# A change to a kernel

A Trainium2 kernel in raw Bass. Each change is traced through the code before it is run; then its result is given, and at the end why.

## The kernel

This version passes the check below. Parts that the changes do not touch are left out, as marked.

~~~python
import numpy as np
from contextlib import ExitStack
from dataclasses import dataclass
import concourse.bass as bass
from concourse import mybir
F32 = mybir.dt.float32
I32 = mybir.dt.int32
U32 = mybir.dt.uint32
ALU = mybir.AluOpType
ACT = mybir.ActivationFunctionType
AX = mybir.AxisListType
P = 128
BATCH, SEQ, DIM = 4, 1024, 256
TOKENS = BATCH * SEQ
KCH = DIM // P
EXPERTS, INNER, TOPK = 8, 512, 2
TILES = TOKENS // P
ICH = INNER // P
LN_EPS = 1e-5
SLOTS = TOKENS * TOPK // P + EXPERTS - 1
PAIRS = SLOTS // 2
# ... lines 22 to 28 stand in the diff
XW = DIM + 4
# ... lines 30 to 37 stand in the diff
RANK = 32
EPS = 1e-6
CT = 16
SUB = 2 * CT
UN = 16
PT = CT * UN
PASSES = SEQ // PT
# ... lines 45 to 47 left out
LOW, PAIR = 3, 2
# ... lines 49 to 54 left out
def clear(nc, sems):
# ... lines 56 to 59 left out
    with nc.Block() as block:
        @block.sync
        def _(sp):
# ... lines 63 to 65 left out
        def _(act):
# ... lines 67 to 69 left out
        def _(dve):
# ... lines 71 to 90 left out
    link(dve.scalar_tensor_tensor(out=tmp[:, :], in0=tmp[:, :], scalar=-0.5, in1=var[:, :], op0=ALU.mult, op1=ALU.mult))
    link(dve.scalar_tensor_tensor(out=root[:, :], in0=tmp[:, :], scalar=1.5, in1=root[:, :], op0=ALU.add, op1=ALU.mult))
class Counting:
    def __init__(self, lasting, s_own):
        self.ones, self.row, self.s_own, self.links = lasting["ones"], lasting["row"], s_own, 0
        k = 64
        self.LT = self.row[:, 0:k]
        self.EXPERT, self.FIRST = (self.row[:, k + EXPERTS * i:k + EXPERTS * (i + 1)] for i in range(2))
        k += 2 * EXPERTS
        self.STEPS, self.COUNT = self.row[:, k:k + TOKENS // P], self.row[:, k + TOKENS // P:]
    def link(self, dve, ins):
        self.links += 1
        ins.then_inc(self.s_own, 1)
        dve.wait_ge(self.s_own, self.links)
class Routing(Counting):
    def __init__(self, table, lasting, sb, sem, banks, rw, ident, rows, slot_u):
        super().__init__(lasting, sem("r_own"))
        self.rw, self.ident, self.lower = rw, ident, lasting["lower"]
        self.next, self.token = table.next, table.token
        self.rows, self.slot_u = rows, slot_u
        self.stats, self.xt = sb("stats", [P, GT, 6]), [sb(f"xt{i}", [P, KCH, P]) for i in range(2)]
# ... lines 112 to 118 left out
        self.p_t, self.p_g, self.p_c = banks
        (self.s_stat, self.s_var, self.s_ln, self.s_std, self.s_xn, self.s_tr, self.s_xt, self.s_gate, self.s_sub, self.s_exp,
         self.s_both, self.s_cnt, self.s_rows) = (
            sem("r_" + n) for n in "stat var ln std xn tr xt gate sub exp both cnt rows".split())
# ... lines 123 to 127 left out
    def load(sp, lasting, cst, s_cst):
        for n in ("lower", "ones", "row", "part"):
            sp.dma_start(lasting[n][:, :], cst[n]).then_inc(s_cst, 16)
# ... lines 131 to 134 left out
    def stats_vector(self, dve, x, i):
        dve.bn_stats(self.stats[:, i, :], x[:, i, :]).then_inc(self.s_stat, 1)
    def moments_vector(self, dve, g):
        r = self
        def link(ins):
            r.link(dve, ins)
        dve.wait_ge(r.s_stat, GT * (g + 1))
        dve.tensor_tensor(r.mean[:, :], r.stats[:, :, 1], r.stats[:, :, 4], ALU.add)
        dve.tensor_tensor(r.dm[:, :], r.stats[:, :, 1], r.stats[:, :, 4], ALU.subtract)
        link(dve.tensor_tensor(r.var[:, :], r.stats[:, :, 2], r.stats[:, :, 5], ALU.add))
        dve.tensor_tensor(r.dm[:, :], r.dm[:, :], r.dm[:, :], ALU.mult)
        dve.tensor_scalar(r.mean[:, :], r.mean[:, :], 0.5, None, ALU.mult)
        link(dve.tensor_scalar(r.var[:, :], r.var[:, :], 1.0 / DIM, LN_EPS, ALU.mult, ALU.add))
        dve.scalar_tensor_tensor(out=r.var[:, :], in0=r.dm[:, :], scalar=0.25, in1=r.var[:, :],
                                 op0=ALU.mult, op1=ALU.add).then_inc(r.s_var, 1)
# ... lines 150 to 158 left out
    def row_vector(self, dve, g, x, i):
        r, b = self, g % len(self.rows)
        dve.tensor_scalar(r.rows[b][:, i, 0:DIM], x[:, i, :], r.mean[:, i:i + 1], r.rstd[:, i:i + 1],
                          ALU.subtract, ALU.mult).then_inc(r.s_xn, 1)
    def logits_vector(self, dve, g):
        r = self
        logits = r.p_g[g].rearrange("p (i e) -> p i e", e=EXPERTS)
# ... lines 166 to 181 left out
        def link(ins):
            r.link(dve, ins)
# ... lines 184 to 190 left out
        def link(ins):
            r.link(dve, ins)
# ... lines 193 to 204 left out
        def link(ins):
            r.link(dve, ins)
# ... lines 207 to 216 left out
        def link(ins):
            r.link(dve, ins)
# ... lines 219 to 228 left out
        def link(ins):
            r.link(dve, ins)
        dve.wait_ge(r.s_cnt, 2 * (g + 1))
        before = r.p_c[g][0].rearrange("p (i e) -> p i e", e=EXPERTS)
# ... lines 233 to 240 left out
    def place_vector(self, dve, g):
        r, b = self, g % len(self.rows)
        def link(ins):
            r.link(dve, ins)
# ... lines 245 to 247 left out
        dve.tensor_copy(r.slot_u[b][:, :, :], r.slot_f[:, :, :]).then_inc(r.s_rows, 1)
    def std_scalar(self, act, g):
        act.wait_ge(self.s_var, g + 1)
        act.activation(self.rstd[:, :], self.var[:, :], ACT.Ln).then_inc(self.s_ln, 1)
        act.wait_ge(self.s_ln, g + 1)
        act.activation(self.rstd[:, :], self.rstd[:, :], ACT.Exp, scale=-0.5).then_inc(self.s_std, 1)
# ... lines 254 to 286 left out
    def late_turn_tensor(self, pe, g, q):
        r, b, n = self, g % len(self.rows), GT * g + 2 * q
        pe.wait_ge(r.s_xn, n + 2)
        pe.wait_ge(r.s_xt, n)
        for i in range(2):
            for k in range(KCH):
                t = pe.transpose(r.late[:, i * DIM + k * P:i * DIM + (k + 1) * P], r.rows[b][:, 2 * q + i, k * P:(k + 1) * P], r.ident[:, :])
            t.then_inc(r.s_tr, 1)
    def late_turn_scalar(self, act, g, q):
        r, n = self, GT * g + 2 * q
        act.wait_ge(r.s_tr, n + 2)
        act.wait_ge(r.s_gate, n)
        for i in range(2):
            act.copy(r.xt[i][:, :, :].rearrange("p k t -> p (k t)"), r.late[:, i * DIM:(i + 1) * DIM]).then_inc(r.s_xt, 1)
    def late_gate_tensor(self, pe, g, q):
        r, n = self, GT * g + 2 * q
        pe.wait_ge(r.s_xt, n + 2)
        for i in range(2):
            for k in range(KCH):
                t = pe.matmul(r.p_g[g][:, (2 * q + i) * EXPERTS:(2 * q + i + 1) * EXPERTS], r.xt[i][:, k, :], r.rw[:, k, :], start=(k == 0), stop=(k == KCH - 1))
            t.then_inc(r.s_gate, 1)
    def count_tensor(self, pe, g):
        r = self
        pe.wait_ge(r.s_both, g + 1)
        if g > 0:
            pe.wait_ge(r.s_rows, g)
        flat = r.both[:, :, :].rearrange("p i e -> p (i e)")
        pe.matmul(r.p_c[g][0], r.lower[:, :], flat, start=True, stop=True).then_inc(r.s_cnt, 1)
        pe.matmul(r.p_c[g][1], r.ones[:, :], flat, start=True, stop=True).then_inc(r.s_cnt, 1)
def scatter(pool, rows, slot_u, xs, s_scat, tiles=range(GT)):
    for i in tiles:
# ... lines 318 to 324 stand in the diff
        self.next, self.token, self.used = sb("next", [P, EXPERTS]), sb("token", [P, GT]), sb("used", [P, EXPERTS + 1])
        self.s_tab, self.s_tail = sem("t_tab"), sem("t_tail")
    def room(self, sb, sem):
        self.need = sb("need", [P, EXPERTS, TOKENS // P])
        self.cnt, self.ntile, self.tend, self.free, self.step = (sb(n, [P, EXPERTS]) for n in ("cnt", "ntile", "tend", "free", "step"))
        self.done, self.tile_f = sb("done", [P, SLOTS, EXPERTS]), sb("tile_f", [P, SLOTS])
        self.s_zero = sem("t_zero")
    def empty(self, pool, rows, part):
        pool.memset(rows[:, :], 0.0).then_inc(self.s_zero, 1)
        pool.wait_ge(self.s_zero, 1)
        pool.tensor_scalar(rows[:, DIM:DIM + 1], part, float(TOKENS), None, ALU.add)
        pool.memset(rows[:, XW - 1:XW], -1.0).then_inc(self.s_zero, 1)
# ... lines 337 to 344 left out
    def entries_vector(self, dve, link, r, a, b):
        t = self
        big, count, done = [P, b - a, EXPERTS], r.COUNT[:, a:b], t.done[:, a:b, :]
        link(dve.tensor_tensor(done, count.unsqueeze(2).to_broadcast(big), t.tend[:, :].unsqueeze(1).to_broadcast(big), ALU.is_ge))
        link(dve.tensor_reduce(t.tab_f[:, a:b], done, AX.X, ALU.add))
        dve.tensor_scalar(t.tab_f[:, a:b], t.tab_f[:, a:b], float(EXPERTS - 1), None, ALU.min)
        link(dve.tensor_tensor(done, done, t.free[:, :].unsqueeze(1).to_broadcast(big), ALU.mult))
        link(dve.tensor_reduce(t.tile_f[:, a:b], done, AX.X, ALU.add))
        link(dve.tensor_tensor(t.tile_f[:, a:b], t.tile_f[:, a:b], count, ALU.add))
    def full_vector(self, dve, r):
        t = self
        def link(ins):
            r.link(dve, ins)
        t.count_vector(dve, link, r, P - 1)
        link(dve.tensor_tensor_scan(t.tend[:, :], r.ones[:, 0:EXPERTS], t.ntile[:, :], 0.0, ALU.mult, ALU.add))
# ... lines 360 to 370 stand in the diff
            r.link(dve, ins)
# ... lines 372 to 378 stand in the diff
    def rest_entries_vector(self, dve, r):
# ... lines 380 to 390 stand in the diff
            sp.wait_ge(self.s_tail, 1)
        row = sp.value_load(self.tail[0:1, e:e + 1], min_val=0, max_val=XS_SPARE - P)
        sp.dma_start(xs[bass.ds(row, P), :], empty[:, :]).then_inc(s, 16)
def spare_rows(eng, empty, xs, s):
    for m in range(SPARE_TILES):
        eng.dma_start(xs[XS_SPARE + m * P:XS_SPARE + (m + 1) * P, :], empty[:, :]).then_inc(s, 16)
def ffn_first(nc, tag, x_in, x1, a, xs, pool_sems):
    with ExitStack() as ctx:
        sems = []
        def sb(name, shape, dt=F32):
            return ctx.enter_context(nc.sbuf_tensor(f"{tag}_{name}", shape, dt))
        def sem(name):
            sems.append(ctx.enter_context(nc.semaphore(f"{tag}_{name}")))
            return sems[-1]
# ... lines 405 to 419 stand in the diff
            for g in range(GROUPS):
                for b in range(BATCH):
                    sp.dma_start(x[g][:, 2 * b:2 * b + 2, :], x_in[b * SEQ + g * PT:b * SEQ + (g + 1) * PT, :].rearrange("(i p) d -> p i d", p=P)).then_inc(s_x[g], 16)
                if g == 0:
                    sp.dma_start(ident[:, :], a["ident"]).then_inc(s_cst, 16)
                    sp.dma_start(rw[:, :, :], a["rwt"]).then_inc(s_cst, 16)
                    Routing.load(sp, lasting, a, s_cst)
            for g in range(GROUPS):
                sp.wait_ge(s_x[g], 16 * BATCH)
                for b in range(BATCH):
# ... lines 430 to 469 stand in the diff
            for g in range(LEAD):
# ... lines 471 to 479 stand in the diff
        sems = []
        def sb(name, shape, dt=F32):
            return ctx.enter_context(nc.sbuf_tensor(f"{tag}_{name}", shape, dt))
        def sem(name):
            sems.append(ctx.enter_context(nc.semaphore(f"{tag}_{name}")))
            return sems[-1]
        psum = [ctx.enter_context(nc.psum_tensor(f"{tag}_bank{i}", [P, 512], F32)) for i in range(8)]
        ident, rw, s_copy = sb("ident", [P, P]), sb("rw", [P, KCH, EXPERTS]), sem("copy")
        s_id, s_cst, s_x, s_init = sem("id"), sem("cst"), sem("x"), sem("init")
        x, empty = sb("x", [P, GT, DIM]), sb("empty", [P, XW])
        lasting = Routing.lasting(sb, a)
        table.room(sb, sem)
        r = Routing(table, lasting, sb, sem, (psum[0:2], [late_gate(psum)], [late_counts(psum)]), rw, ident,
                    [sb("rows", [P, GT, XW])], [sb("slot_u", [P, TOPK, GT], U32)])
        def first_sync(sp):
            wts.load(sp, a, range(1))
            sp.dma_start(ident[:, :], a["ident"]).then_inc(s_id, 16)
        def next_sync(sp, load):
            sp.wait_ge(wts.s, 32)
# ... lines 499 to 505 stand in the diff
            for m in range(AHEAD, AHEAD + 2):
                load(m, m % 2)
        def first_scalar(act):
            act.preload_act_table_set("silu_and_others")
        def first_tensor(pe):
            pe.wait_ge(s_id, 16)
        def first_gpsimd(pool):
            pool.wait_ge(s_cst, 16 * 5)
            table.empty(pool, empty, lasting["part"][:, 0:1])
            pool.wait_ge(s_x, 16 * BATCH)
        def copy_out(sp):
            for g in range(GROUPS):
                rows = slice(g * TOKENS // GROUPS, (g + 1) * TOKENS // GROUPS)
                sp.dma_start(out[rows, :].rearrange("(p i) d -> p (i d)", p=P),
                             x2[rows, :].rearrange("(p i) d -> p (i d)", p=P)).then_inc(s_copy, 16)
# ... lines 521 to 528 stand in the diff
def late_counts(psum):
    return psum[7][:, P:P + GT * EXPERTS], psum[7][:, 2 * P:2 * P + GT * EXPERTS]
@dataclass
class Front:
    sync: object
    next_sync: object
    vector: object
    scalar: object
    tensor: object
    gpsimd: object
@dataclass
class Late:
    r: object
    g: int
    x: object
    s_x: object
    s_cst: object
    constants: int
    s_init: object
# ... lines 548 to 553 stand in the diff
        self.s = sem("w")
    def load(self, sp, a, which):
        for e in which:
            if e > 0:
                sp.wait_ge(self.s, 32 * e)
            sp.dma_start(self.w1[:, e * 2048:(e + 1) * 2048].rearrange("p (k f) -> p k f", k=KCH), a["w1t"][e]).then_inc(self.s, 16)
# ... lines 560 to 572 stand in the diff
    place = [sb(f"place{i}", [P, 1], U32) for i in range(2)]
    first, weight, place_f = ([sb(f"{n}{i}", [P, 1]) for i in range(2)] for n in ("first", "weight", "place_f"))
    s_out = [pool_sems["out0"], pool_sems["out1"]]
    w1, w2 = wts.w1, wts.w2
# ... lines 577 to 583 stand in the diff
    s_g, s_u, s_silu, s_act = sem("g"), sem("u"), sem("silu"), sem("act")
    s_now = [sem("gate_now"), sem("up_now")]
    s_y, s_ys, s_go = sem("y"), sem("ys"), sem("go")
# ... lines 587 to 593 stand in the diff
        else:
            eng.wait_ge(s_in[b], 16 * j + (16 - 8 * ahead))
    def fetch(eng, copy, m, b, half):
        e = eng.value_load(table.expert[0:1, bass.ds(m, 1)], min_val=0, max_val=EXPERTS - 1)
        eng.wait_ge(wts.s, e * 32 + 32)
        src = w1[:, :].rearrange("p (e k s f) -> p e k s f", e=EXPERTS, k=KCH, s=2)[:, bass.ds(e, 1), :, half, :]
        copy(half_now[half][b][:, :, :], src.rearrange("p e k f -> p (e k) f")).then_inc(s_now[half], 1)
    with nc.Block() as block:
        @block.sync
        def _(sp):
            def load(m, b):
                if not early(m, ahead):
# ... lines 606 to 612 stand in the diff
            for b in range(2):
# ... lines 614 to 629 stand in the diff
            if finish is not None:
                for b in range(2):
                    sp.wait_ge(s_out[b], 16 * (PAIRS + 1 - b))
                finish(sp)
        @block.tensor
        def _(pe):
# ... lines 636 to 664 left out
            def expert(m):
                return pe.value_load(table.expert[0:1, bass.ds(m, 1)], min_val=0, max_val=EXPERTS - 1)
            def step(j, b, last=False):
                m = 2 * j + b
                lead = isinstance(m, int) and m == 0
                if not last:
                    turn_rows(m + 1, j + (b == 1), 1 - b)
                up(m, b, 0)
                up(m, b, 1)
# ... lines 674 to 700 stand in the diff
            down(SLOTS - 1, 0, expert(SLOTS - 1))
# ... lines 702 to 714 stand in the diff
            def step(m, b, last=False):
                act.wait_ge(s_xT, m + 1)
                if not early(m):
                    act.wait_ge(s_u, m - 1)
                act.copy(rowsT[b][:, :], p_x).then_inc(s_xTs, 1)
                if isinstance(m, int):
                    route(m)
                act.wait_ge(s_g, m + 1)
                if not early(m):
                    act.wait_ge(s_y, m - 1)
                act.activation(inner[b][:, :], p_g[b][:, :], ACT.Silu).then_inc(s_silu, 1)
                if not last:
                    fetch(act, act.copy, m + 1, 1 - b, 0)
# ... lines 728 to 740 stand in the diff
        @block.vector
        def _(dve):
            def meta(m, j, b):
                arrived(dve, m, j, b)
                row = tile(m, b)
                if not early(m):
                    dve.wait_ge(s_ys, m - 1)
                dve.tensor_tensor(first[b][:, :], row[:, DIM + 3:DIM + 4], table.tab_f[:, bass.ds(m, 1)], ALU.is_equal).then_inc(s_first, 1)
# ... lines 749 to 760 left out
            def step(m, j, b, last=False):
                dve.wait_ge(s_silu, m + 1)
                dve.wait_ge(s_u, m + 1)
                dve.tensor_tensor(inner[b][:, :], inner[b][:, :], p_u[b][:, :], ALU.mult).then_inc(s_act, 1)
                if not last:
                    fetch(dve, dve.tensor_copy, m + 1, 1 - b, 1)
                if not (isinstance(m, int) and m == 0):
                    weigh(m - 1, j if b == 1 else j - 1, 1 - b)
# ... lines 769 to 815 stand in the diff
            weigh(SLOTS - 1, PAIRS, 0)
        @block.gpsimd
        def _(pool):
            def step(m, j, b):
                pool.wait_ge(s_ys, m + 1)
                if not (isinstance(m, int) and m == 0):
                    pool.wait_ge(s_out[1 - b], 16 * j if b == 0 else 16 * j + 16)
# ... lines 823 to 836 stand in the diff
            for b in range(2):
                pool.wait_ge(s_out[b], 16 * (PAIRS + 1 - b))
def attn_constants():
# ... lines 840 to 852 left out
def attn(nc, x1, x2, xs, w, f_scr, table, pool_sems):
    cst = w
    with ExitStack() as ctx:
        def last(name, shape, dt=F32):
            return ctx.enter_context(nc.sbuf_tensor(f"at_{name}", shape, dt))
        kept = []
        psum = [ctx.enter_context(nc.psum_tensor(f"at_bank{i}", [P, 512], F32)) for i in range(2)]
# ... lines 860 to 866 left out
        ident, headsum, headcol = last("ident", [P, P]), last("headsum", [P, P]), last("headcol", [P, HD])
# ... lines 868 to 880 left out
        for n in ("w", "init", "stat", "in0", "in1"):
            kept.append(ctx.enter_context(nc.semaphore(f"at_{n}")))
        s_w, s_init, s_stat, *s_x = kept
        begin = ctx.enter_context(ExitStack())
        first_rows = {n: begin.enter_context(nc.sbuf_tensor(f"begin_{n}", [P, BATCH * PT // P, DIM], F32)) for n in ("xa", "ya")}
        first_rows["stats"] = begin.enter_context(nc.sbuf_tensor("begin_stats", [P, BATCH * PT // P, 6], F32))
        with nc.Block() as block:
            @block.sync
            def _(sp):
                for b in range(BATCH):
                    sp.dma_start(first_rows["xa"][:, 2 * b:2 * b + 2, :], token_rows(x1, b * SEQ, PT // P)).then_inc(s_x[b // 2], 16)
# ... lines 892 to 902 left out
            def _(dve):
                dve.memset(epsk[:, :], EPS)
                dve.memset(eps4[:, :], 4 * EPS)
                dve.memset(mask[:, :], 1.0).then_inc(s_init, 1)
                dve.wait_ge(s_init, 1)
# ... lines 908 to 910 left out
                xa, stats = first_rows["xa"], first_rows["stats"]
                for h in range(2):
                    dve.wait_ge(s_x[h], 16 * BATCH // 2)
                    for i in range(h * BATCH * PT // P // 2, (h + 1) * BATCH * PT // P // 2):
                        dve.bn_stats(stats[:, i, :], xa[:, i, :]).then_inc(s_stat, 1)
# ... lines 916 to 920 left out
        def emission(tag):
            scope, sems = ExitStack(), []
            def sb(name, shape, dt=F32, at=scope):
                return at.enter_context(nc.sbuf_tensor(f"{tag}_{name}", shape, dt))
            def sem(name):
                sems.append(scope.enter_context(nc.semaphore(f"{tag}_{name}")))
                return sems[-1]
            return scope, sb, sem, sems
        def routing(sb, sem, banks):
            return Routing(table, lasting, sb, sem, banks, rw, ident, [kept_rows], [kept_slots])
# ... lines 931 to 934 left out
        def rows(sb, z, b, begins):
# ... lines 936 to 938 left out
                b["stats"] = sb("stats", [P, BATCH * PT // P, 6], at=z)
# ... lines 940 to 949 left out
        scope, sb, sem, sems = emission("begin")
# ... lines 951 to 961 left out
def between(nc, sb, sem, psum, prev, nxt, env, z, routing):
    (x2, xs, wq, wk, wo, wcat, wrank, ident, headsum, epsk, eps4, k, q, kb, gt, xT, fg, lf, table, pool_sems) = (
        env[n] for n in ("x2 xs wq wk wo wcat wrank ident headsum epsk eps4 k q kb gt xT fg lf table pool_sems").split())
    o, xr, xa, ya, stats = (z[n] for n in ("o", "xr", "xa", "ya", "stats"))
# ... lines 966 to 970 left out
    def rows(t, n, b, first=0):
        return t[bass.ds(first + b * SEQ + n * PT, PT), :].rearrange("(i p) d -> p i d", p=P)
    with ExitStack() as scope:
# ... lines 974 to 990 left out
        with nc.Block() as block:
            @block.sync
            def _(sp):
# ... lines 994 to 1002 left out
            def _(pool):
# ... lines 1004 to 1014 left out
            def _(pe):
# ... lines 1016 to 1078 left out
            def _(act):
# ... lines 1080 to 1149 left out
            def _(dve):
                n = [0]
                def link(ins):
                    n[0] += 1
                    ins.then_inc(s_dve, 1)
                    dve.wait_ge(s_dve, n[0])
# ... lines 1156 to 1210 left out
def decays_and_triangles(nc, sb, sem, psum, s, env, last=False):
# ... lines 1212 to 1214 left out
    with ExitStack() as outer:
# ... lines 1216 to 1226 left out
        with ExitStack() as scope:
# ... lines 1228 to 1236 left out
            kf, late = tb("kf", [P, PT]), tb("late", [P, 2, PT // 2])
            prod = [tb(f"prod{i}", [P, UN * FE]) for i in range(2)]
            if last:
                env["table"].room(tb, sem)
# ... lines 1241 to 1269 left out
            with nc.Block() as block:
# ... lines 1271 to 1422 left out
                def _(pe):
# ... lines 1424 to 1458 left out
                def _(sp):
# ... lines 1460 to 1467 left out
def pass_rows(t, n, b, first=0):
    return t[bass.ds(first + b * SEQ + n * PT, PT), :].rearrange("(i p) d -> p i d", p=P)
def invert(nc, scope, sb, sem, psum, s, env, a_sb, a_top, tk, s_tk, regroup):
    ident, ta, mask, xT, fg, wv, wrank, v, gt = (env[n] for n in "ident ta mask xT fg wv wrank v gt".split())
    def tb(name, shape):
        return sb(name, shape, at=scope)
# ... lines 1474 to 1480 left out
    KEYS, GROUPS = 4 * LOW, 6 * LOW
# ... lines 1482 to 1508 left out
        return bass.AP(tensor=tk, offset=first, ap=[[HQ * FE, P]] + inner)
    def inverse(eng):
        n = [0]
        def step(ins):
            n[0] += 1
            ins.then_inc(s_inv, 1)
            if n[0] > 1:
                eng.wait_ge(s_inv, n[0] - 1)
        for size, m in enumerate(SIZES):
# ... lines 1518 to 1546 left out
            def xmult(kk):
                rows = m - kk
                out = blk(tm, m, m, 0, m) if kk == 0 else pv[kk % 3][:, :, 0:rows, :]
                return eng.tensor_tensor(out, blk(tm, m + kk, rows, m + kk, m, di=0), z[:, :, kk:kk + 1, :].to_broadcast([P, blocks, rows, m]), ALU.mult)
            def xadd(kk):
                rows = m - kk
# ... lines 1553 to 1557 left out
    with nc.Block() as block:
        @block.sync
        def _(sp):
            regroup(sp, CHAINS - 1)
        @block.gpsimd
        def _(pool):
            scatter(pool, env["kept_rows"], env["kept_slots"], env["xs"], env["pool_sems"]["scat"])
            pool.wait_ge(env["pool_sems"]["scat"], (s + 1) * (16 * TOPK * GT))
        @block.tensor
        def _(pe):
# ... lines 1568 to 1601 left out
        def _(act):
            def zeros(shape):
                return bass.AP(tensor=mask, offset=0, ap=[[UN * GS, P]] + [[0, n] for n in shape])
            def rest():
# ... lines 1606 to 1655 left out
        def _(dve):
# ... lines 1657 to 1665 left out
def scan(nc, sb, sem, psum, s, env, z, nxt):
    k, q, kb, v, eg, ek, ta, S = (env[n] for n in "k q kb v eg ek ta S".split())
    o, xa, stats, s_pre, s_nxt = (z[n] for n in ("o", "xa", "stats", "pre", "nxt"))
# ... lines 1669 to 1672 left out
    with ExitStack() as scope:
# ... lines 1674 to 1690 left out
        with nc.Block() as block:
            @block.sync
            def _(sp):
# ... lines 1694 to 1701 left out
            def _(pool):
# ... lines 1703 to 1726 left out
            def _(pe):
# ... lines 1728 to 1762 left out
            def _(act):
# ... lines 1764 to 1771 left out
                def step(u, b, first, last):
                    for f in range(2):
                        act.wait_ge(s_u[f], u + 1)
                        if not (isinstance(u, int) and u == 0):
                            act.wait_ge(s_d[f], u)
                        act.copy(U[f][:, :, :].rearrange("p c v -> p (c v)"), b_u[f]).then_inc(s_U[f], 1)
                    for f in range(2):
                        act.wait_ge(s_dS[f], u + 1)
                        act.copy(o[:, HC * f:HC * f + HC, bass.ds(u * CT, CT)], b_p[f][:, :, SUB:KQ]).then_inc(s_O[f], 1)
                    if not last:
                        stage(u + 2, b, False)
# ... lines 1783 to 1792 left out
            def _(dve):
# ... lines 1794 to 1796 left out
                def step(u, b, last, row=None):
                    for f in range(2):
# ... lines 1799 to 1807 left out
                        dve.tensor_tensor(D[f][:, :, :], S[:, ch, :], eg[:, ch, bass.ds(u * GS + CT, 1)].to_broadcast([P, HC, HD]), ALU.mult).then_inc(s_dec[f], 1)
                    if not last:
                        turn(u + 1, 1 - b)
                    if row is not None:
                        dve.bn_stats(stats[:, bass.ds(row, 1), :].rearrange("p a s -> p (a s)"),
                                     xa[:, bass.ds(row, 1), :].rearrange("p a d -> p (a d)")).then_inc(s_stat, 1)
# ... lines 1814 to 1826 left out
                with dve.Fori(1, STAT // 2) as j:
                    for b in range(2):
                        step(2 * j + b, b, False)
                if nxt is not None:
                    dve.wait_ge(s_nxt, 16 * BATCH)
                with dve.Fori(STAT // 2, (STAT + NT) // 2) as j:
                    for b in range(2):
                        step(2 * j + b, b, False, 2 * j + b - STAT if nxt is not None else None)
                step(UN - 2, 0, False)
                step(UN - 1, 1, True)
# ... lines 1837 to 1843 stand in the diff
    with ExitStack() as ctx:
        pool_sems = [pool_dma_semaphores(nc, ctx, tag) for tag in ("pool1", "pool2")]
        x1, x2 = scratch("x1", [SUM_ROWS, DIM]), scratch("x2", [SUM_ROWS, DIM])
        xs = scratch("xs", [XS_ROWS + TOPK * GT * P, XW])
# ... lines 1848 to 1854 stand in the diff
    def chunks(w):
        return w.reshape(KCH, P, -1).transpose(1, 0, 2)
    w = {n: i["L0_attn_" + n] for n in "Wq Wk Wv Wf1 Wf2 Wbeta Wog1 Wog2 norm_w Wo".split()}
    return {
        "x": i["L0_attn_x"].reshape(TOKENS, DIM),
# ... lines 1860 to 1880 left out
~~~

## The check

Each version is built for the chip and then run in the instruction-level simulator with its race detector on. The run must end, and the outputs must be finite and agree with the reference within bounds. A version can fail by a data race, a semaphore race, a deadlock, NaN or inf, wrong values, a read of memory that it has not written, or a refusal by the build. The simulator fills memory that was never written with NaN and refuses most reads of bytes that still belong to an earlier tile. The race detector takes semaphore waits and drains, with what follows from them, as order. Queue order serves between TensorE's matmuls and transposes, except in the row-tile case below; on another engine it does not order a compute instruction's write after an earlier compute instruction's read, whatever the distance. It also counts as data races, when nothing orders them, two engines on one PSUM bank and 32-partition quadrant, reads included; two matmuls from different row tiles of one tiling mode into one bank and quadrant; and two Pool instructions in which different Q7 cores both read or both write the same 16 partitions, the cores being counted from each operand's start partition. A wait on an engine's compute instruction covers its earlier compute instructions. Most reads of SBUF or PSUM bytes last written under another tensor's name are refused, padding included.

## Change 1, to the kernel above

~~~diff
--- before.py
+++ after.py
@@ -22,7 +22,7 @@
 assert SLOTS == 2 * PAIRS + 1
 SPARE_TILES = EXPERTS - 1
 AHEAD = 10
-FULL = 32
+READY = 4
 ROOM = TOKENS + P
 XS_SPARE = EXPERTS * ROOM
 XS_ROWS = XS_SPARE + SPARE_TILES * P
@@ -30,8 +30,7 @@
 SUM_ROWS = TOKENS + P
 GROUPS = 4
 GT = TOKENS // P // GROUPS
-LEAD = GROUPS - 1
-assert FULL % 2 == 0 and FULL * P <= LEAD * (TOKENS // GROUPS) * TOPK - EXPERTS * (P - 1)
+LEAD, CHOSEN = 2, GROUPS - 1
 HEADS, HD = 8, 32
 HQ = P // HD
 CHAINS = (HEADS // HQ) * BATCH
@@ -318,7 +317,8 @@
         for c in range(TOPK):
             pool.indirect_dma_start(xs, bass.IndirectOffsetOnAxis(ap=slot_u[:, c, i:i + 1], axis=0), rows[:, i, :], None).then_inc(s_scat, 16)
 class Table:
-    def __init__(self, sb, sem):
+    def __init__(self, sb, sem, groups):
+        self.full = (groups * (TOKENS // GROUPS) * TOPK - EXPERTS * (P - 1)) // (2 * P) * 2
         self.tab_f = sb("tab_f", [P, SLOTS])
         self.expert, self.tile = sb("tab_e", [1, SLOTS], I32), sb("tab_t", [1, SLOTS], I32)
         self.tail = sb("tail", [1, EXPERTS], I32)
@@ -360,11 +360,11 @@
         dve.tensor_scalar(t.free[:, :], t.ntile[:, :], -1.0, float(ROOM // P), ALU.mult, ALU.add)
         dve.memset(t.used[:, EXPERTS:EXPERTS + 1], 0.0)
         link(dve.tensor_tensor(t.step[:, :], t.tend[:, :], t.ntile[:, :], ALU.subtract))
-        link(dve.tensor_scalar(t.step[:, :], t.step[:, :], float(FULL), None, ALU.min))
-        link(dve.scalar_tensor_tensor(out=t.used[:, 0:EXPERTS], in0=t.tend[:, :], scalar=float(FULL), in1=t.step[:, :], op0=ALU.min, op1=ALU.subtract))
-        t.entries_vector(dve, link, r, 0, FULL)
-        dve.tensor_copy(t.expert[:, 0:FULL], t.tab_f[0:1, 0:FULL]).then_inc(t.s_tab, 1)
-        dve.tensor_copy(t.tile[:, 0:FULL], t.tile_f[0:1, 0:FULL]).then_inc(t.s_tab, 1)
+        link(dve.tensor_scalar(t.step[:, :], t.step[:, :], float(t.full), None, ALU.min))
+        link(dve.scalar_tensor_tensor(out=t.used[:, 0:EXPERTS], in0=t.tend[:, :], scalar=float(t.full), in1=t.step[:, :], op0=ALU.min, op1=ALU.subtract))
+        t.entries_vector(dve, link, r, 0, t.full)
+        dve.tensor_copy(t.expert[:, 0:t.full], t.tab_f[0:1, 0:t.full]).then_inc(t.s_tab, 1)
+        dve.tensor_copy(t.tile[:, 0:t.full], t.tile_f[0:1, 0:t.full]).then_inc(t.s_tab, 1)
     def rest_vector(self, dve, r):
         t = self
         def link(ins):
@@ -372,7 +372,7 @@
         dve.tensor_copy(t.tail[:, :], t.next[0:1, :]).then_inc(t.s_tail, 1)
         t.count_vector(dve, link, r, 0)
         link(dve.tensor_tensor(t.ntile[:, :], t.ntile[:, :], t.used[:, 0:EXPERTS], ALU.subtract))
-        link(dve.tensor_tensor_scan(t.tend[:, :], r.ones[:, 0:EXPERTS], t.ntile[:, :], float(FULL), ALU.mult, ALU.add))
+        link(dve.tensor_tensor_scan(t.tend[:, :], r.ones[:, 0:EXPERTS], t.ntile[:, :], float(t.full), ALU.mult, ALU.add))
         link(dve.tensor_tensor(t.step[:, :], t.used[:, 1:EXPERTS + 1], t.used[:, 0:EXPERTS], ALU.subtract))
         link(dve.tensor_tensor(t.step[:, :], t.step[:, :], t.ntile[:, :], ALU.subtract))
         link(dve.tensor_scalar(t.free[:, :], t.step[:, :], float(ROOM // P), None, ALU.add))
@@ -380,11 +380,11 @@
         t = self
         def link(ins):
             r.link(dve, ins)
-        t.entries_vector(dve, link, r, FULL, SLOTS)
-        dve.tensor_copy(t.expert[:, FULL:SLOTS], t.tab_f[0:1, FULL:SLOTS]).then_inc(t.s_tab, 1)
-        rest = t.tile_f[0:1, FULL:SLOTS]
-        link(dve.tensor_scalar(rest, rest, t.used[0:1, 0:1], float(FULL), ALU.add, ALU.subtract))
-        dve.tensor_copy(t.tile[:, FULL:SLOTS], rest).then_inc(t.s_tab, 1)
+        t.entries_vector(dve, link, r, t.full, SLOTS)
+        dve.tensor_copy(t.expert[:, t.full:SLOTS], t.tab_f[0:1, t.full:SLOTS]).then_inc(t.s_tab, 1)
+        rest = t.tile_f[0:1, t.full:SLOTS]
+        link(dve.tensor_scalar(rest, rest, t.used[0:1, 0:1], float(t.full), ALU.add, ALU.subtract))
+        dve.tensor_copy(t.tile[:, t.full:SLOTS], rest).then_inc(t.s_tab, 1)
     def tail_rows(self, sp, e, empty, xs, s):
         if e == 0:
             sp.wait_ge(self.s_zero, 2)
@@ -405,15 +405,15 @@
         psum = [ctx.enter_context(nc.psum_tensor(f"{tag}_bank{i}", [P, 512], F32)) for i in range(8)]
         ident, rw = sb("ident", [P, P]), sb("rw", [P, KCH, EXPERTS])
         wts = Weights(sb, sem)
-        table = Table(sb, sem)
+        table = Table(sb, sem, LEAD)
         s_cst, s_init, s_copy = sem("cst"), sem("init"), sem("copy")
         s_x = [sem(f"x{g}") for g in range(GROUPS)]
         x = [sb(f"x{i}", [P, GT, DIM]) for i in range(GROUPS)]
         empty = sb("empty", [P, XW])
         lasting = Routing.lasting(sb, a)
         table.room(sb, sem)
-        p_g = [psum[2 + g % 2][:, 0:GT * EXPERTS] for g in range(LEAD)] + [late_gate(psum)]
-        p_c = [(psum[4][:, 0:GT * EXPERTS], psum[5][:, 0:GT * EXPERTS])] * LEAD + [late_counts(psum)]
+        p_g = [psum[2 + g % 2][:, 0:GT * EXPERTS] for g in range(CHOSEN)] + [late_gate(psum)]
+        p_c = [(psum[4][:, 0:GT * EXPERTS], psum[5][:, 0:GT * EXPERTS])] * CHOSEN + [late_counts(psum)]
         r = Routing(table, lasting, sb, sem, (psum[0:2], p_g, p_c), rw, ident, [sb(f"rows{i}", [P, GT, XW]) for i in range(GROUPS)],
                     [sb(f"slot_u{i}", [P, TOPK, GT], U32) for i in range(GROUPS)])
         def first_sync(sp):
@@ -430,40 +430,47 @@
                     sp.dma_start(token_rows(x1, b * SEQ + g * PT, PT // P), x[g][:, 2 * b:2 * b + 2, :]).then_inc(s_copy, 16)
             sp.wait_ge(table.s_zero, 2)
             spare_rows(sp, empty, xs, s_init)
-            wts.load(sp, a, range(EXPERTS))
+            wts.load(sp, a, range(READY))
+            sp.wait_ge(s_copy, 16 * BATCH * LEAD)
+        def next_sync(sp, load):
+            for m in range(2, AHEAD):
+                load(m, m % 2)
+            wts.load(sp, a, range(READY, EXPERTS))
+            for m in range(AHEAD, AHEAD + 2):
+                load(m, m % 2)
         def first_vector(dve):
             dve.wait_ge(s_cst, 16 * 6)
             r.link(dve, Routing.start(dve, table, lasting))
-            for g in range(LEAD + 1):
-                if g < LEAD:
-                    dve.wait_ge(s_x[g], 16 * BATCH)
-                    for i in range(GT):
-                        r.stats_vector(dve, x[g], i)
-                    r.moments_vector(dve, g)
+            for g in range(CHOSEN + 1):
+                dve.wait_ge(s_x[g], 16 * BATCH)
+                for i in range(GT):
+                    r.stats_vector(dve, x[g], i)
+                r.moments_vector(dve, g)
                 if g > 0:
                     r.logits_vector(dve, g - 1)
-                if g < LEAD:
+                if g < CHOSEN:
                     r.norm_vector(dve, g, x[g])
                 if g > 0:
                     r.choose_vector(dve, g - 1)
-            table.full_vector(dve, r)
+                if g == LEAD:
+                    table.full_vector(dve, r)
         def first_scalar(act):
             act.preload_act_table_set("natural_log_exp_and_others")
-            for g in range(LEAD + 1):
-                if g < LEAD:
-                    r.std_scalar(act, g)
+            for g in range(CHOSEN + 1):
+                r.std_scalar(act, g)
                 if g > 0:
                     r.choose_scalar(act, g - 1)
-                if g < LEAD:
+                if g < CHOSEN:
                     r.turn_scalar(act, g)
+            act.preload_act_table_set("silu_and_others")
         def first_tensor(pe):
             pe.wait_ge(s_cst, 16 * 6)
-            for g in range(LEAD + 1):
+            for g in range(CHOSEN + 1):
                 if g > 0:
                     r.count_tensor(pe, g - 1)
-                if g < LEAD:
+                if g < CHOSEN:
                     r.gate_tensor(pe, g)
-            pe.wait_ge(r.s_rows, LEAD)
+            pe.wait_ge(r.s_rows, CHOSEN)
         def first_gpsimd(pool):
             pool.wait_ge(s_cst, 16 * 6)
             table.empty(pool, empty, lasting["part"][:, 0:1])
@@ -471,9 +478,12 @@
                 pool.wait_ge(r.s_rows, g + 1)
                 scatter(pool, r.rows[g], r.slot_u[g], xs, pool_sems["scat"])
             pool.wait_ge(s_copy, 16 * BATCH * GROUPS)
-        first = Front(first_sync, None, first_vector, first_scalar, first_tensor, first_gpsimd)
-        late = Late(r, LEAD, x[LEAD], s_x[LEAD], s_cst, 16 * 6, s_init, SPARE_TILES, empty, 16 * TOPK * GT * LEAD)
-        experts(nc, sb, sem, psum, a, ident, table, wts, xs, x1, pool_sems, first, late, 0)
+        spent = [t[:, :, :].rearrange("p i d -> p (i d)") for t in x[0:LEAD]]
+        ahead = [spent[m % LEAD][:, m // LEAD * XW:(m // LEAD + 1) * XW] for m in range(AHEAD)]
+        first = Front(first_sync, next_sync, first_vector, first_scalar, first_tensor, first_gpsimd)
+        late = Late(r, CHOSEN, x[CHOSEN], s_x[CHOSEN], s_cst, 16 * 6, s_init, SPARE_TILES, empty, 16 * TOPK * GT * LEAD,
+                    [LEAD, CHOSEN], Slots(None, None, 0, 1, 6, 8, 9, 13))
+        experts(nc, sb, sem, psum, a, ident, table, wts, xs, x1, pool_sems, first, late, ahead)
         clear(nc, sems)
 def ffn_second(nc, tag, a, table, x2, out, xs, pool_sems):
     with ExitStack() as ctx:
@@ -499,7 +509,7 @@
             for m in range(2, AHEAD):
                 load(m, m % 2)
             for b in range(BATCH):
-                sp.dma_start(x[:, 2 * b:2 * b + 2, :], token_rows(x2, b * SEQ + LEAD * PT, PT // P)).then_inc(s_x, 16)
+                sp.dma_start(x[:, 2 * b:2 * b + 2, :], token_rows(x2, b * SEQ + CHOSEN * PT, PT // P)).then_inc(s_x, 16)
             sp.dma_start(rw[:, :, :], a["rwt"]).then_inc(s_cst, 16)
             Routing.load(sp, lasting, a, s_cst)
             wts.load(sp, a, range(1, EXPERTS))
@@ -521,8 +531,10 @@
             sp.wait_ge(s_copy, 16 * GROUPS)
         wts = Weights(sb, sem)
         first = Front(first_sync, next_sync, None, first_scalar, first_tensor, first_gpsimd)
-        late = Late(r, 0, x, s_x, s_cst, 16 * 5, s_init, 0, empty, 16 * TOPK * GT * PASSES)
-        experts(nc, sb, sem, psum, a, ident, table, wts, xs, x2, pool_sems, first, late, AHEAD, copy_out)
+        late = Late(r, 0, x, s_x, s_cst, 16 * 5, s_init, 0, empty, 16 * TOPK * GT * PASSES,
+                    [0], Slots(2, 4, 6, 7, 12, 14, 15, 19))
+        ahead = [sb(f"ahead{i}", [P, XW])[:, :] for i in range(AHEAD)]
+        experts(nc, sb, sem, psum, a, ident, table, wts, xs, x2, pool_sems, first, late, ahead, copy_out)
         clear(nc, sems)
 def late_gate(psum):
     return psum[7][:, 0:GT * EXPERTS]
@@ -548,6 +560,18 @@
     spares: int
     empty: object
     scattered: int
+    groups: list
+    slots: object
+@dataclass
+class Slots:
+    stats: object
+    moments: object
+    rows: int
+    turns: int
+    logits: int
+    shares: int
+    ranks: int
+    scatters: int
 class Weights:
     def __init__(self, sb, sem):
         self.w1, self.w2 = sb("w1", [P, EXPERTS * KCH * 2 * INNER]), sb("w2", [P, EXPERTS * ICH * DIM])
@@ -560,13 +584,9 @@
             sp.dma_start(self.w2[:, e * 1024:(e + 1) * 1024].rearrange("p (k f) -> p k f", k=ICH), a["w2t"][e]).then_inc(self.s, 16)
 def token_rows(t, first, count):
     return t[first:first + count * P, :].rearrange("(i p) d -> p i d", p=P)
-STATS, MOMENTS, ROWS, TURNS = 2, 4, 6, 7
-LOGITS, SHARES, RANKS, SCATTERS = 12, 14, 15, 20
-COUNTS = RANKS + 1
-assert COUNTS % 2 == 0 and LOGITS % 2 == 0 and (RANKS + 7) % 2 == 0 and (SCATTERS + GT) % 2 == 0 and SCATTERS + GT < FULL - 2
-def experts(nc, sb, sem, psum, a, ident, table, wts, xs, total, pool_sems, first_of, late, ahead, finish=None):
+def experts(nc, sb, sem, psum, a, ident, table, wts, xs, total, pool_sems, first_of, late, rows_ahead, finish=None):
     rows = [sb(f"tile{i}", [P, XW]) for i in range(2)]
-    rows_ahead = [sb(f"ahead{i}", [P, XW]) for i in range(ahead)]
+    ahead = len(rows_ahead)
     rowsT = [sb(f"tileT{i}", [P, KCH * P]) for i in range(2)]
     inner = [sb(f"inner{i}", [P, ICH * P]) for i in range(2)]
     yout = [sb(f"yout{i}", [P, DIM]) for i in range(2)]
@@ -577,7 +597,8 @@
     half_now = [[sb(f"{n}{i}", [P, KCH, INNER]) for i in range(2)] for n in ("gate_now", "up_now")]
     p_x, p_y = psum[0][:, 0:DIM], psum[6][:, 0:DIM]
     p_g, p_u = [psum[2], psum[3]], [psum[4], psum[5]]
-    r, g = late.r, late.g
+    r, g, at, full = late.r, late.g, late.slots, table.full
+    gathered = 16 * TOPK * GT * len(late.groups)
     r.late = psum[1]
     s_in, s_ahead = [sem(f"in{i}") for i in range(2)], [sem(f"ahead{i}") for i in range(ahead)]
     s_xT, s_xTs, s_first, s_place, s_wt = sem("xT"), sem("xTs"), sem("first"), sem("place"), sem("wt")
@@ -587,7 +608,7 @@
     def early(m, first=0):
         return isinstance(m, int) and m < first + 2
     def tile(m, b):
-        return rows_ahead[m] if early(m, ahead - 2) else rows[b]
+        return rows_ahead[m] if early(m, ahead - 2) else rows[b][:, :]
     def arrived(eng, m, j, b):
         if early(m, ahead - 2):
             eng.wait_ge(s_ahead[m], 16)
@@ -606,7 +627,7 @@
                     sp.wait_ge(s_xT, m - 1)
                     sp.wait_ge(s_wt, m - 1)
                 t = sp.value_load(table.tile[0:1, bass.ds(m, 1)], min_val=0, max_val=XS_SPARE // P + SPARE_TILES - 1)
-                sp.dma_start(tile(m, b)[:, :], xs[bass.ds(t * P, P), :]).then_inc(s_ahead[m] if early(m, ahead - 2) else s_in[b], 16)
+                sp.dma_start(tile(m, b), xs[bass.ds(t * P, P), :]).then_inc(s_ahead[m] if early(m, ahead - 2) else s_in[b], 16)
             first_of.sync(sp)
             sp.wait_ge(table.s_tab, 2)
             sp.wait_ge(pool_sems["scat"], late.scattered)
@@ -614,16 +635,16 @@
                 load(b, b)
             if first_of.next_sync is not None:
                 first_of.next_sync(sp, load)
-            with sp.Fori(ahead // 2 + 1, (FULL - EXPERTS) // 2) as j:
+            with sp.Fori(ahead // 2 + 1, (full - EXPERTS) // 2) as j:
                 for b in range(2):
                     load(2 * j + b, b)
             for e in range(EXPERTS):
-                load(FULL - EXPERTS + e, e % 2)
+                load(full - EXPERTS + e, e % 2)
                 table.tail_rows(sp, e, late.empty, xs, late.s_init)
             sp.wait_ge(late.s_init, 16 * (late.spares + EXPERTS))
-            sp.wait_ge(pool_sems["scat"], late.scattered + 16 * TOPK * GT)
+            sp.wait_ge(pool_sems["late"], gathered)
             sp.wait_ge(table.s_tab, 4)
-            with sp.Fori(FULL // 2, PAIRS) as j:
+            with sp.Fori(full // 2, PAIRS) as j:
                 for b in range(2):
                     load(2 * j + b, b)
             load(SLOTS - 1, 0)
@@ -674,27 +695,25 @@
                 if not lead:
                     down(m - 1, 1 - b, expert(m - 1))
             def route(m):
-                if m == TURNS:
+                if m == at.turns:
                     pe.wait_ge(late.s_cst, late.constants)
-                if TURNS < m <= TURNS + GT // 2:
-                    r.late_gate_tensor(pe, g, m - TURNS - 1)
-                if TURNS <= m < TURNS + GT // 2:
-                    r.late_turn_tensor(pe, g, m - TURNS)
-                if m == COUNTS:
+                if at.turns < m <= at.turns + GT // 2:
+                    r.late_gate_tensor(pe, g, m - at.turns - 1)
+                if at.turns <= m < at.turns + GT // 2:
+                    r.late_turn_tensor(pe, g, m - at.turns)
+                if m == at.ranks + 1:
                     r.count_tensor(pe, g)
             first_of.tensor(pe)
             pe.wait_ge(table.s_tab, 2)
             turn_rows(0, 0, 0)
-            step(0, 0)
-            step(0, 1)
-            for m in range(2, COUNTS + 2):
+            for m in range((at.ranks + 1) // 2 * 2 + 2):
                 step(m // 2, m % 2)
                 route(m)
-            with pe.Fori(COUNTS // 2 + 1, FULL // 2) as j:
+            with pe.Fori((at.ranks + 1) // 2 + 1, full // 2) as j:
                 step(j, 0)
                 step(j, 1)
             pe.wait_ge(table.s_tab, 4)
-            with pe.Fori(FULL // 2, PAIRS) as j:
+            with pe.Fori(full // 2, PAIRS) as j:
                 step(j, 0)
                 step(j, 1)
             step(PAIRS, 0, last=True)
@@ -702,13 +721,13 @@
         @block.scalar
         def _(act):
             def route(m):
-                if m == MOMENTS + 1:
+                if at.moments is not None and m == at.moments + 1:
                     act.preload_act_table_set("natural_log_exp_and_others")
                     r.std_scalar(act, g)
                     act.preload_act_table_set("silu_and_others")
-                if TURNS < m <= TURNS + GT // 2:
-                    r.late_turn_scalar(act, g, m - TURNS - 1)
-                if m == LOGITS + 1:
+                if at.turns < m <= at.turns + GT // 2:
+                    r.late_turn_scalar(act, g, m - at.turns - 1)
+                if m == at.logits + 1:
                     act.preload_act_table_set("natural_log_exp_and_others")
                     r.choose_scalar(act, g)
                     act.preload_act_table_set("silu_and_others")
@@ -728,13 +747,13 @@
             first_of.scalar(act)
             act.wait_ge(table.s_tab, 2)
             fetch(act, act.copy, 0, 0, 0)
-            for m in range(LOGITS + 2):
+            for m in range(at.logits // 2 * 2 + 2):
                 step(m, m % 2)
-            with act.Fori(LOGITS // 2 + 1, FULL // 2 - 1) as j:
+            with act.Fori(at.logits // 2 + 1, full // 2 - 1) as j:
                 for b in range(2):
                     step(2 * j + b, b)
             act.wait_ge(table.s_tab, 4)
-            with act.Fori(FULL // 2 - 1, PAIRS) as j:
+            with act.Fori(full // 2 - 1, PAIRS) as j:
                 for b in range(2):
                     step(2 * j + b, b)
             step(SLOTS - 1, 0, last=True)
@@ -769,47 +788,46 @@
                 if not last:
                     meta(m + 1, j + (b == 1), 1 - b)
             def route(m):
-                if m == STATS:
+                if m == at.stats:
                     dve.wait_ge(late.s_x, 16 * BATCH)
                     dve.wait_ge(late.s_cst, late.constants)
-                if STATS <= m < STATS + 2:
-                    for i in range((m - STATS) * GT // 2, (m - STATS + 1) * GT // 2):
+                if at.stats is not None and at.stats <= m < at.stats + 2:
+                    for i in range((m - at.stats) * GT // 2, (m - at.stats + 1) * GT // 2):
                         r.stats_vector(dve, late.x, i)
-                if m == MOMENTS:
+                if m == at.moments:
                     r.moments_vector(dve, g)
-                if m == ROWS:
+                if m == at.rows:
                     r.refine_vector(dve, g)
-                if ROWS <= m < ROWS + GT // 2:
+                if at.rows <= m < at.rows + GT // 2:
                     for i in range(2):
-                        r.row_vector(dve, g, late.x, 2 * (m - ROWS) + i)
-                if m == LOGITS:
+                        r.row_vector(dve, g, late.x, 2 * (m - at.rows) + i)
+                if m == at.logits:
                     r.logits_vector(dve, g)
-                if m == SHARES:
+                if m == at.shares:
                     r.share_vector(dve, g)
-                if m == RANKS:
+                if m == at.ranks:
                     r.rank_vector(dve, g)
-                if m == RANKS + 1:
+                if m == at.ranks + 1:
                     r.pick_vector(dve, g)
-                if m == RANKS + 2:
                     r.note_vector(dve, g)
-                if m == RANKS + 3:
+                if m == at.ranks + 2:
                     r.slot_vector(dve, g)
-                if m == RANKS + 4:
+                if m == at.ranks + 3:
                     r.place_vector(dve, g)
-                if m == RANKS + 5:
+                if m == at.ranks + 4:
                     table.rest_vector(dve, r)
-                if m == RANKS + 6:
+                if m == at.ranks + 5:
                     table.rest_entries_vector(dve, r)
             if first_of.vector is not None:
                 first_of.vector(dve)
             dve.wait_ge(table.s_tab, 2)
             fetch(dve, dve.tensor_copy, 0, 0, 1)
             meta(0, 0, 0)
-            for m in range(RANKS + 7):
+            for m in range((at.ranks + 5) // 2 * 2 + 2):
                 step(m, m // 2, m % 2)
                 route(m)
             dve.wait_ge(table.s_tab, 4)
-            with dve.Fori((RANKS + 7) // 2, PAIRS) as j:
+            with dve.Fori((at.ranks + 5) // 2 + 1, PAIRS) as j:
                 for b in range(2):
                     step(2 * j + b, j, b)
             step(SLOTS - 1, PAIRS, 0, last=True)
@@ -823,14 +841,20 @@
                 pool.sem_inc(s_go, 1)
                 pool.indirect_dma_start(total, bass.IndirectOffsetOnAxis(ap=place[b][:, 0:1], axis=0), yout[b][:, :], None,
                                         compute_op=ALU.add).then_inc(s_out[b], 16)
+            def route(m, n, at):
+                if m == at:
+                    pool.wait_ge(r.s_rows, n + 1)
+                if at <= m < at + GT:
+                    b = n % len(r.rows)
+                    scatter(pool, r.rows[b], r.slot_u[b], xs, pool_sems["late"], range(m - at, m - at + 1))
             first_of.gpsimd(pool)
-            for m in range(SCATTERS + GT):
+            last = (at.scatters + GT + 1) // 2
+            for m in range(2 * last):
+                for n in late.groups[:-1]:
+                    route(m, n, 0)
+                route(m, g, at.scatters)
                 step(m, m // 2, m % 2)
-                if m == SCATTERS:
-                    pool.wait_ge(r.s_rows, g + 1)
-                if m >= SCATTERS:
-                    scatter(pool, r.rows[g % len(r.rows)], r.slot_u[g % len(r.rows)], xs, pool_sems["scat"], range(m - SCATTERS, m - SCATTERS + 1))
-            with pool.Fori((SCATTERS + GT) // 2, PAIRS) as j:
+            with pool.Fori(last, PAIRS) as j:
                 for b in range(2):
                     step(2 * j + b, j, b)
             step(SLOTS - 1, PAIRS, 0)
@@ -1837,7 +1861,7 @@
                 if nxt is not None:
                     dve.wait_ge(s_stat, NT)
 def pool_dma_semaphores(nc, ctx, tag):
-    return {n: ctx.enter_context(nc.semaphore(f"{tag}_{n}")) for n in ("scat", "out0", "out1")}
+    return {n: ctx.enter_context(nc.semaphore(f"{tag}_{n}")) for n in ("scat", "late", "out0", "out1")}
 def macaron(nc, a, x, out):
     def scratch(name, shape):
         return nc.dram_tensor(name, shape, F32, kind="Internal").ap()
@@ -1848,7 +1872,7 @@
         ffn_first(nc, "ffn1", x, x1, a, xs, pool_sems[0])
         def sb(name, shape, dt=F32):
             return ctx.enter_context(nc.sbuf_tensor(f"table_{name}", shape, dt))
-        table = Table(sb, lambda n: ctx.enter_context(nc.semaphore(f"table_{n}")))
+        table = Table(sb, lambda n: ctx.enter_context(nc.semaphore(f"table_{n}")), CHOSEN)
         attn(nc, x1, x2, xs, a, scratch("f", [CHAINS, HQ, UN * FE]), table, pool_sems[1])
         ffn_second(nc, "ffn2", a, table, x2, out, xs, pool_sems[1])
 def layouts(i):
~~~

### Trace

1. The diff in order.
- Constants: FULL=32 goes, READY=4 arrives, LEAD becomes 2, CHOSEN=3.
- Table: a per-table `full`, used for bounds in `full_vector`, `rest_vector` and `rest_entries_vector`.
- ffn_first, setup: `Table(sb, sem, LEAD)`, and `p_g`/`p_c` lists sized by CHOSEN.
- ffn_first, SP: loads READY experts, waits on `s_copy`, and gets a `next_sync`.
- ffn_first, compute: vector, scalar and tensor fronts run through group 3's moments. The pool front scatters LEAD groups.
- ffn_first, `ahead`: ten slices of `x[0]` and `x[1]`.
- Late/Slots: `groups` and per-call slot numbers. ffn_second keeps its own ahead tiles.
- experts: loops bounded by `at` and `full`, `late` semaphore for late scatters, pool `route`.
- attn's table is built with CHOSEN.

2. `full`. For two groups: (2·1024·2 − 8·127)//256·2 = 3080//256·2 = 24. For three: 5128//256·2 = 40. SLOTS = 64+7 = 71 and PAIRS = 35. Can 24 full tiles always exist? 4096 entries less at most 1016 in partial tiles leaves 3080, that is 24.06 tiles. With three groups 5128/128 = 40.06. Both bounds hold.

3. When is `full_vector` run? At g=2 the order is moments(2), logits(1), norm(2), choose(1), then the table. `next` then counts groups 0 and 1, and their scatters are 2·8·2 DMAs, 512 on `scat`, equal to `late.scattered` = 16·2·8·2. The count agrees.

4. SP loads in the first call: 0 and 1, then 2..9, then 10 and 11 from `next_sync`; `Fori(6, 8)` gives 12..15; the tail loop gives 16..23; after `s_tab` 4, `Fori(12, 35)` gives 24..69, then 70. In the second call `Fori(6, 16)` gives 12..31, then 32..39, then 40 on. No slot is missed or doubled.

5. Can the tail wait deadlock? `tail_rows(0)` waits for `s_tail`, raised by DVE in `rest_vector` at m = 9+4 = 13, while SP has already loaded through 16. The DVE static loop is range(16), containing 14 for the rest entries, and resumes at j=8, m=16. ACT's static range is 8, then `Fori(4, 11)` reaches m=21 before `s_tab` 4. PE's static range is 12, then `Fori(6, 12)` reaches m=23. Each passes m=14 before its `s_tab` 4 wait. No cycle appears.

6. Late routing of group 3: rows at m=0..3, turns at 1..4, gates at 2..5, logits at 6, choose on ACT at 7, shares at 8, ranks at 9, counts and picks at 10, slots at 11, place at 12. Pool waits `s_rows` 4 at m=13, before `step(13)`; DVE at m=12 needs only earlier pool steps. Group 2's scatter waits for `s_rows` 3, reached in the front. Group 3's `refine_vector` reads what moments(3) and `std_scalar(3)` made in the front. The None slots are guarded or compare false.

7. The `late` semaphore: group 2 and group 3 each add 16·16 = 256, so `gathered` = 512 in the first call and 256 in the second. SP waits only for the total. Separating it from `scat` matters: early late scatters could otherwise fill SP's wait for 512.

8. PSUM: groups 0..2 use banks 0 to 5, and `pe.wait_ge(r.s_rows, CHOSEN)` precedes the experts' use. All three groups' counts have been consumed by DVE by then. The late transposes use bank 1 and the late gate bank 7, as assigned.

9. Weights: READY loads 0..3, then 4..7. `load` waits `32 * e` before issuing expert e, so for e=4 it waits 128, the exact total issued so far. `fetch` waits `e * 32 + 32`. Only one expert's two DMAs are outstanding at a time, so each threshold has one meaning.

10. The new tiles: `spent[m % LEAD][:, m // LEAD * XW:...]`. XW=260; m=9 gives x[1] columns 1040..1300, below 8·256 = 2048. Slices are distinct. Who read those bytes earlier? DVE stats and norm of groups 0 and 1, and the SP copies `token_rows(x1, ...) <- x[g]`. The DVE readers precede the `s_tab` increments (norm(1) comes before `full_vector`), and SP waits `s_tab` 2 before `load(0, 0)`. That side closes.

11. Does the copy side close? SP runs `for g in range(GROUPS)`: wait `s_x[g]` 64, then four copies with `.then_inc(s_copy, 16)`. Nothing in that loop waits on `s_copy`. By hand: after g=0, 64 issued; g=1, 128; g=2, 192; g=3, 256. Then `s_zero`, spare rows, weights, and only then `sp.wait_ge(s_copy, 16 * BATCH * LEAD)`, a wait for 128 with 256 possible.

12. Which increments may satisfy 128? The eight copies of groups 2 and 3 also supply 128, as do mixtures of partial completions. The Trainium skill's page "DMA: Bandwidth & Descriptors" states that completion is not FIFO per issuing engine, and that two in-flight DMAs sharing a semaphore let a later one's completions fill an earlier wait. So 128 does not show that x[0] and x[1] have been read.

13. Could another wait stand in? `s_x[g]` covers the input loads only. The weight waits cover weight DMAs, not `s_copy`. `s_tab` covers DVE work. Pool waits `s_copy` 256, but independently of SP's `load(0, 0)`; no signal from there reaches SP first. None of these closes it. The earlier code waited for the `s_copy` total only, and its first call had no ahead tiles.

14. Consequence: `load(0, 0)` writes x[0] columns 0..259 while group 0's copy may still be reading them. The wait itself is ambiguous first, met by increments of groups 2/3 in place of groups 0/1; the data overlap follows from it.

15. Forecast: table bounds, loops, late slots and scatters hold. The fault is the partial `s_copy` wait, present on every schedule because all sixteen copies are issued ahead of it. It should be reported as a semaphore race. A data race on x[0] or x[1] is the second possible label for the same gap.

Verdict before the run: it fails with a semaphore race (chance of passing: 14 in 100).

### Result

The version passed the check. It also gave the right result on a Trainium2 chip.

## Why change 1 passed

A near version failed with a semaphore race:

~~~text
SemaphoreRace: Pool (I-3717) increments semaphore 100:pool1_scat from 512 to 528 and is not ordered after SP (I-117)'s wait for it >= 512, which can be met by Pool (I-3618) (incremented it to 16), Pool (I-3621) (incremented it to 32), Pool (I-3624) (incremented it to 48), Pool (I-3627) (incremented it to 64), Pool (I-3630) (incremented it to 80), Pool (I-3633) (incremented it to 96), Pool (I-3636) (incremented it to 112), Pool (I-3639) (incremented it to 128), Pool (I-3642) (incremented it to 144), Pool (I-3645) (incremented it to 160), Pool (I-3648) (incremented it to 176), Pool (I-3651) (incremented it to 192), Pool (I-3654) (incremented it to 208), Pool (I-3657) (incremented it to 224), P [cut]
~~~

From that version to this one:

~~~diff
--- before.py
+++ after.py
@@ -643,5 +643,5 @@
                 table.tail_rows(sp, e, late.empty, xs, late.s_init)
             sp.wait_ge(late.s_init, 16 * (late.spares + EXPERTS))
-            sp.wait_ge(pool_sems["scat"], late.scattered + gathered)
+            sp.wait_ge(pool_sems["late"], gathered)
             sp.wait_ge(table.s_tab, 4)
             with sp.Fori(full // 2, PAIRS) as j:
@@ -707,10 +707,8 @@
             pe.wait_ge(table.s_tab, 2)
             turn_rows(0, 0, 0)
-            step(0, 0)
-            step(0, 1)
-            for m in range(2, at.ranks // 2 * 2 + 2):
+            for m in range((at.ranks + 1) // 2 * 2 + 2):
                 step(m // 2, m % 2)
                 route(m)
-            with pe.Fori(at.ranks // 2 + 1, full // 2) as j:
+            with pe.Fori((at.ranks + 1) // 2 + 1, full // 2) as j:
                 step(j, 0)
                 step(j, 1)
@@ -826,9 +824,9 @@
             fetch(dve, dve.tensor_copy, 0, 0, 1)
             meta(0, 0, 0)
-            for m in range(at.ranks // 2 * 2 + 6):
+            for m in range((at.ranks + 5) // 2 * 2 + 2):
                 step(m, m // 2, m % 2)
                 route(m)
             dve.wait_ge(table.s_tab, 4)
-            with dve.Fori(at.ranks // 2 + 3, PAIRS) as j:
+            with dve.Fori((at.ranks + 5) // 2 + 1, PAIRS) as j:
                 for b in range(2):
                     step(2 * j + b, j, b)
@@ -849,5 +847,5 @@
                 if at <= m < at + GT:
                     b = n % len(r.rows)
-                    scatter(pool, r.rows[b], r.slot_u[b], xs, pool_sems["scat"], range(m - at, m - at + 1))
+                    scatter(pool, r.rows[b], r.slot_u[b], xs, pool_sems["late"], range(m - at, m - at + 1))
             first_of.gpsimd(pool)
             last = (at.scatters + GT + 1) // 2
@@ -1864,5 +1862,5 @@
                     dve.wait_ge(s_stat, NT)
 def pool_dma_semaphores(nc, ctx, tag):
-    return {n: ctx.enter_context(nc.semaphore(f"{tag}_{n}")) for n in ("scat", "out0", "out1")}
+    return {n: ctx.enter_context(nc.semaphore(f"{tag}_{n}")) for n in ("scat", "late", "out0", "out1")}
 def macaron(nc, a, x, out):
     def scratch(name, shape):
~~~

The riskiest spot is group 2's scatter, now issued at m=0 before Pool's `step`. SP waits for 512 on `scat` before its first load, and nothing orders that scatter after the wait or after the increments that it counts. In the near version it also incremented `scat`. The message shows this: Pool I-3717 takes `pool1_scat` from 512 to 528, unordered after SP I-117's wait for 512. Here `pool_sems["late"]` takes every late scatter, and SP waits on it only for `gathered` = 16·2·8·2 = 512, its full total. `scat` then ends at exactly 512. The rule comes from the message. Before the change, late scatters followed `step(20)`, whose `s_ys` wait lay downstream of SP's loads, and so of its `scat` wait.

Reuse of `x[0]` and `x[1]` is likely held by `sp.wait_ge(self.s, 32 * e)` inside `wts.load(sp, a, range(READY))`. Expert 0's weights follow all sixteen x1 copies on SP's queue. The Trainium skill's DMA page says a semaphore increment is a strongly ordered write, landing after all earlier writes of its SDMA engine. A full count on 16 engines therefore covers the copies, so all 256 of `s_copy` is in before the wait for 128. That the checker orders it this way is an inference.

The trace in hindsight. Step 13 went wrong: "The weight waits cover weight DMAs, not `s_copy`." It looked only at semaphore names. For e=1 the load waits for 32, expert 0's full total, and those DMAs were issued on SP after every copy. Step 12 cited the page's non-FIFO warning, but its example is a later k=1 DMA; 128-partition weight tiles likely use k=16 (the source shape of `w1t` is not printed). The strongly ordered increment on that page, with the printed `wts.load` before the `s_copy` wait, would have pointed to the copies being finished, if the weight DMAs run on all 16 engines. Steps 14 and 15 fall with it: the 128 is a weak number, but on this reading no increment of groups 2 and 3 is still pending when it is tested. Step 7 did find why `late` must be separate from `scat`, without testing that the early scatter is unordered.

To carry over. When a wait asks for less than the total already issued, check whether an earlier full-count wait on a later DMA of the same queue, spread over all 16 engines, already covers those DMAs. When a DMA is moved earlier, check that its increments cannot reach a semaphore whose wait is still open, unless they are ordered after the increments that the wait counts.
